# A change to a kernel

A Trainium2 kernel in raw Bass. Each change is traced through the code before it is run; then its result is given, and at the end why.

## The kernel

This version passes the check below. Lines that stand in the diff are not repeated here, as marked.

~~~python
from contextlib import ExitStack
# ... lines 2 to 7 stand in the diff
ACT = mybir.ActivationFunctionType
AX = mybir.AxisListType
P = 128
FIELDS = 32
DIM = 32
MAPS = 128
GROUPS = 4
PER_GROUP = DIM // GROUPS
HALF = PER_GROUP // 2
COLS = HALF * P
HQ, HI = 8, 4
# ... lines 19 to 25 stand in the diff
    B = ids.shape[0]
    TILES = B // P
    STRIPS = TILES * 2 * GROUPS
    CTX = dense_t.shape[0]
    N1, N2 = w_top1.shape[1], w_top2.shape[1]
    M1, M2 = N1 // P, N2 // P
    x_rows = nc.dram_tensor("x_rows", [STRIPS, 2 * FIELDS, COLS], F32).ap()
    cur0_rows = nc.dram_tensor("cur0_rows", [2, MAPS, COLS], F32).ap()
    with ExitStack() as ctx:
        def sb(name, shape, dt=F32):
            return ctx.enter_context(nc.sbuf_tensor(name, shape, dt))
        def psum(name, shape):
            return ctx.enter_context(nc.psum_tensor(name, shape, F32))
# ... lines 39 to 71 stand in the diff
        ps_top = psum("ps_top", [P, 2, COLS])
        ids_in = sem("ids_in")
# ... lines 74 to 121 stand in the diff
                sp.wait_ge(cur0_stored, (a + 1) * DMA)
                rows = cur0_rows[s].rearrange("(q j) c -> q (j c)", j=MJ)
                sp.dma_start(
                    cur0_rep[:, s].rearrange("p j c -> p (j c)"),
                    rows.unsqueeze(0).to_broadcast([HQ, MQ, MJ * COLS]),
                ).then_inc(cur0_rep_in[s], DMA)
# ... lines 128 to 232 stand in the diff
                                     bias=bt1[:, m:m + 1]).then_inc(top_act, 1)
            for m in range(M2):
                act.wait_ge(top_sum, M1 + m + 1)
                nc.scalar.activation(h2[:, m, :], ps_top[:, m % 2, 0:B], ACT.Relu,
                                     bias=bt2[:, m:m + 1]).then_inc(top_act, 1)
            act.wait_ge(top_sum, M1 + M2 + 1)
# ... lines 239 to 361 stand in the diff
                    pe.wait_ge(top_act, m - 1)
# ... lines 363 to 369 stand in the diff
                    last = nc.tensor.matmul(ps_top[:, m % 2, 0:B], wt2[:, k, m * P:(m + 1) * P], h1[:, k, :],
                                            start=(k == 0), stop=(k == M1 - 1))
                last.then_inc(top_sum, 1)
            pe.wait_ge(top_act, M1 + M2)
            for k in range(M2):
                last = nc.tensor.matmul(ps_top[0:1, 0, 0:B], wt3[:, k:k + 1], h2[:, k, :],
                                        start=(k == 0), stop=(k == M2 - 1))
            last.then_inc(top_sum, 1)
def kernel(**inputs):
    import numpy as np
    import concourse.bacc as bacc
    from concourse.bass_utils import run_bass_kernel_spmd
    nc = bacc.Bacc("TRN2", target_bir_lowering=False, num_devices=1)
    arrays = {}
    def dram_in(name, a):
        a = np.ascontiguousarray(a)
        arrays[name] = a
        return nc.dram_tensor(name, a.shape, mybir.dt.from_np(a.dtype), kind="ExternalInput").ap()
    filter_0 = np.asarray(inputs["L0_rec_filter_0"]).reshape(FIELDS, FIELDS, MAPS)
    dense_t = dram_in("dense_t", np.asarray(inputs["dense_ctx"]).T)
    ids = dram_in("ids_in", inputs["ids"])
    tables = [dram_in(f"tbl_{f}", inputs[f"tbl_{f}"]) for f in range(FIELDS)]
    top = [dram_in(n, inputs[n]) for n in ("W_top1", "b_top1", "W_top2", "b_top2", "W_top3")]
    w0_wide = dram_in("w0_wide", np.concatenate([filter_0, filter_0], axis=1))
    w0_tall = dram_in("w0_tall", np.concatenate([filter_0, filter_0], axis=0))
    w1 = dram_in("w1", inputs["L0_rec_filter_1"])
    identity = dram_in("identity", np.eye(P, dtype=np.float32))
    out = nc.dram_tensor("y", (inputs["ids"].shape[0], 1), F32, kind="ExternalOutput").ap()
    build_cin_tower(nc, dense_t, ids, tables, *top, w0_wide, w0_tall, w1, identity, out)
    r = run_bass_kernel_spmd(nc, [arrays], core_ids=[0])
    return r.results[0]["y"]
~~~

## The check

Each version is built for the chip and then run in the instruction-level simulator with its race detector on. The run must end, and the outputs must be finite and agree with the reference within bounds. A version can fail by a data race, a semaphore race, a deadlock, NaN or inf, wrong values, a read of memory that it has not written, or a refusal by the build. The simulator fills memory that was never written with NaN and refuses most reads of bytes that still belong to an earlier tile.

## Change 1, to the kernel above

~~~diff
--- before.py
+++ after.py
@@ -2,6 +2,7 @@
 import concourse.bass as bass
 from concourse import mybir
 F32 = mybir.dt.float32
+F32R = mybir.dt.float32r
 I32 = mybir.dt.int32
 U32 = mybir.dt.uint32
 ALU = mybir.AluOpType
@@ -19,7 +20,11 @@
 MQ, MJ = 16, 8
 SHIFTS = 16
 ST = 4
-RING = 4
+NJ = 5
+CJ = MJ - NJ
+NATIVE = NJ + 1
+ORDER = [("n", 0), ("c", 0), ("n", 1), ("c", 1), ("n", 2), ("c", 2), ("n", 3), ("n", 4)]
+RING = 3
 DMA = 16
 def build_cin_tower(nc: bass.Bass, dense_t, ids, tables, w_top1, b_top1, w_top2, b_top2, w_top3,
                     w0_wide, w0_tall, w1, identity, out):
@@ -39,33 +44,41 @@
         def sem(name):
             return ctx.enter_context(nc.semaphore(name))
         ids_sb = sb("ids_sb", [P, TILES, FIELDS], I32)
-        emb = sb("emb", [P, TILES, FIELDS, DIM])
+        emb = sb("emb", [P, TILES * FIELDS * DIM])
         ident = sb("ident", [P, P])
         xt = sb("xt", [P, 2, COLS])
         w0 = sb("w0", [P, ST, MAPS])
-        w0_last = sb("w0_last", [SHIFTS, MAPS])
-        w1_sb = sb("w1_sb", [P, HI, MJ, MAPS])
-        x_shift = sb("x_shift", [P, 2, ST, COLS])
-        x_four = sb("x_four", [P, 2, COLS])
-        x_far = sb("x_far", [SHIFTS, 2, COLS])
+        w0_far = sb("w0_far", [3 * FIELDS, MAPS], F32R)
+        w1_sb = sb("w1_sb", [P, HI, NJ, MAPS])
+        w1_hi = sb("w1_hi", [P, HI, CJ, MAPS], F32R)
+        w1_lo = sb("w1_lo", [P, HI, CJ, MAPS], F32R)
+        x_shift = sb("x_shift", [P, ST, COLS])
+        x_four = sb("x_four", [P, COLS])
+        x_far = sb("x_far", [3 * FIELDS, COLS])
         x_rep = sb("x_rep", [P, 2, HI, COLS])
         cur0 = sb("cur0", [P, 2, COLS])
+        cur1 = sb("cur1", [P, 2, COLS])
         cur0_rep = sb("cur0_rep", [P, 2, MJ, COLS])
-        z0 = sb("z0", [P, ST, COLS])
-        z0_last = sb("z0_last", [SHIFTS, COLS])
-        z1 = sb("z1", [P, RING, HI, COLS])
-        acc = sb("acc", [P, 2, TILES, COLS])
-        pooled = sb("pooled", [P, 2, B])
-        ctx_sb = sb("ctx_sb", [CTX, B])
-        wt1 = sb("wt1", [P, 2, N1])
-        wt1_ctx = sb("wt1_ctx", [CTX, N1])
-        wt2 = sb("wt2", [P, M1, N2])
+        z = sb("z", [P, RING, HI, COLS])
+        z_whole = sb("z_whole", [P, HI, COLS])
+        z_hi = sb("z_hi", [P, 2, HI, COLS], F32R)
+        z_lo = sb("z_lo", [P, 2, HI, COLS], F32R)
+        far_whole = sb("far_whole", [3 * FIELDS, COLS])
+        far = sb("far", [3 * FIELDS, COLS], F32R)
+        acc = sb("acc", [P, 2, COLS])
+        zero = sb("zero", [P, 1])
         wt3 = sb("wt3", [P, M2])
         bt1 = sb("bt1", [P, M1])
         bt2 = sb("bt2", [P, M2])
-        w0a, w0b = z1[:, 0, :, 0:MAPS], z1[:, 1, :, 0:MAPS]
-        w0a_last, w0b_last = z1[0:SHIFTS, 2, 0, 0:MAPS], z1[0:SHIFTS, 2, 1, 0:MAPS]
-        h1, h2, y_sb = z1[:, 0, 0:M1, 0:B], z1[:, 1, 0:M2, 0:B], z1[0:1, 2, 0, 0:B]
+        w0a, w0b = z[:, 1, :, 0:MAPS], z[:, 2, :, 0:MAPS]
+        w0_far_raw = z[0:3 * FIELDS, 0, 0, 0:MAPS]
+        w1_raw = z_whole[:, :, 0:CJ * MAPS].rearrange("p i (j n) -> p i j n", n=MAPS)
+        h1, h2, y_sb = z[:, 0, 0:M1, 0:B], z[:, 1, 0:M2, 0:B], z[0:1, 2, 0, 0:B]
+        pooled = emb[:, 0:2 * B].rearrange("p (l b) -> p l b", l=2)
+        wt1 = emb[:, 2 * B:2 * B + 2 * N1].rearrange("p (k n) -> p k n", k=2)
+        wt2 = emb[:, 2 * B + 2 * N1:2 * B + 2 * N1 + M1 * N2].rearrange("p (k n) -> p k n", k=M1)
+        at = 2 * B + 2 * N1 + M1 * N2
+        wt1_ctx, ctx_sb = emb[0:CTX, at:at + N1], emb[0:CTX, at + N1:at + N1 + B]
         ps_x = psum("ps_x", [P, 2, COLS])
         ps0 = psum("ps0", [P, 2, COLS])
         ps1 = psum("ps1", [P, 2, COLS])
@@ -74,48 +87,103 @@
         ident_in = sem("ident_in")
         w0_in = sem("w0_in")
         w1_in = sem("w1_in")
+        w1_raw_in = sem("w1_raw_in")
         top_in = sem("top_in")
         gathered = [sem(f"gathered{t}") for t in range(TILES)]
-        w0_ready = sem("w0_ready")
+        w_high = sem("w_high")
+        w_ready = sem("w_ready")
         x_turned = sem("x_turned")
         x_copied = sem("x_copied")
         x_stored = [sem(f"x_stored{s}") for s in range(2)]
-        shift_in = [sem(f"shift_in{s}") for s in range(2)]
+        shift_in = sem("shift_in")
         rep_in = [sem(f"rep_in{s}") for s in range(2)]
         cur0_rep_in = [sem(f"cur0_rep_in{s}") for s in range(2)]
-        z0_ready = sem("z0_ready")
+        z_ready = sem("z_ready")
+        z_used = sem("z_used")
+        whole_ready = sem("whole_ready")
+        hi_ready = sem("hi_ready")
+        lo_ready = sem("lo_ready")
+        halves_used = sem("halves_used")
+        far_whole_ready = sem("far_whole_ready")
+        far_hi_ready = sem("far_hi_ready")
+        far_ready = sem("far_ready")
         l0_done = sem("l0_done")
         cur0_ready = sem("cur0_ready")
         cur0_stored = sem("cur0_stored")
-        z1_ready = sem("z1_ready")
-        z1_used = sem("z1_used")
+        cur1_ready = sem("cur1_ready")
         acc0_done = sem("acc0_done")
         acc1_done = sem("acc1_done")
-        acc_zeroed = sem("acc_zeroed")
-        pooled_ready = sem("pooled_ready")
+        zeroed = sem("zeroed")
+        folded = sem("folded")
         top_sum = sem("top_sum")
         top_act = sem("top_act")
         y_stored = sem("y_stored")
+        W0_DMAS = 2 * SHIFTS // ST + 1
+        TOP_DMAS = 7
+        SHIFT_DMAS = 3
+        TURN_STEP = 3
+        def z_index(a, k):
+            return NATIVE * (a - 1) + 1 + k
         block = ctx.enter_context(nc.Block())
         @block.gpsimd
         def _(pool):
-            pool.wait_ge(ids_in, DMA)
-            for t in range(TILES):
+            def gather(t):
+                tile = emb[:, t * FIELDS * DIM:(t + 1) * FIELDS * DIM].rearrange("p (f d) -> p f d", d=DIM)
                 for f in range(FIELDS):
                     nc.gpsimd.indirect_dma_start(
-                        out=emb[:, t, f, :], out_offset=None, in_=tables[f],
+                        out=tile[:, f, :], out_offset=None, in_=tables[f],
                         in_offset=bass.IndirectOffsetOnAxis(
                             ap=ids_sb[:, t, f:f + 1].bitcast(U32), axis=0),
                     ).then_inc(gathered[t], DMA)
+            def add(layer, a, r):
+                cur, ready, done = ((cur0, cur0_ready, acc0_done), (cur1, cur1_ready, acc1_done))[layer]
+                pool.wait_ge(ready, a + 1)
+                if r == 0:
+                    nc.gpsimd.tensor_tensor(acc[:, layer, :], cur[:, 0, :], zero[:].to_broadcast([P, COLS]),
+                                            ALU.add).then_inc(done, 1)
+                else:
+                    pool.wait_ge(done, a)
+                    nc.gpsimd.tensor_tensor(acc[:, layer, :], acc[:, layer, :], cur[:, r % 2, :],
+                                            ALU.add).then_inc(done, 1)
+            def fold(t):
+                pool.wait_ge(acc0_done, 2 * GROUPS * (t + 1))
+                pool.wait_ge(acc1_done, 2 * GROUPS * (t + 1))
+                nc.gpsimd.tensor_tensor(acc[:, :, 0:2 * P], acc[:, :, 0:2 * P], acc[:, :, 2 * P:4 * P],
+                                        ALU.add).then_inc(folded, 1)
+                pool.wait_ge(folded, 2 * t + 1)
+                nc.gpsimd.tensor_tensor(pooled[:, :, bass.ds(t * P, P)], acc[:, :, 0:P], acc[:, :, P:2 * P],
+                                        ALU.add).then_inc(folded, 1)
+                pool.wait_ge(folded, 2 * t + 2)
+            nc.gpsimd.memset(zero[:], 0.0).then_inc(zeroed, 1)
+            pool.wait_ge(ids_in, DMA)
+            gather(0)
+            gather(1)
+            pool.wait_ge(zeroed, 1)
+            add(0, 0, 0)
+            add(0, 1, 1)
+            gather(2)
+            gather(3)
+            add(1, 0, 0)
+            add(1, 1, 1)
+            for r in range(2, 2 * GROUPS):
+                add(0, r, r)
+                add(1, r, r)
+            pool.wait_ge(x_turned, 2 * TILES)
+            fold(0)
+            with pool.Fori(1, TILES) as t:
+                for r in range(2 * GROUPS):
+                    add(0, 2 * GROUPS * t + r, r)
+                    add(1, 2 * GROUPS * t + r, r)
+                fold(t)
         @block.sync
         def _(sp):
-            def store_x(half_tile, s):
+            def store_x(half_tile):
+                s = half_tile % 2
                 sp.wait_ge(x_copied, half_tile + 1)
+                strips = x_rows[half_tile * GROUPS:(half_tile + 1) * GROUPS]
                 for twice in range(2):
-                    for g in range(GROUPS):
-                        sp.dma_start(
-                            x_rows[half_tile * GROUPS + g, twice * FIELDS:(twice + 1) * FIELDS, :],
-                            xt[g:P:GROUPS, s, :]).then_inc(x_stored[s], DMA)
+                    sp.dma_start(strips[:, twice * FIELDS:(twice + 1) * FIELDS, :].rearrange("g f c -> f g c"),
+                                 xt[:, s, :]).then_inc(x_stored[s], DMA)
             def copy_cur0(a, s):
                 sp.wait_ge(cur0_ready, a + 1)
                 sp.dma_start(cur0_rows[s], cur0[:, s, :]).then_inc(cur0_stored, DMA)
@@ -128,105 +196,129 @@
             sp.dma_start(ids_sb[:], ids.rearrange("(t p) f -> p t f", p=P)).then_inc(ids_in, DMA)
             sp.dma_start(ident[:], identity).then_inc(ident_in, DMA)
             for sq in range(SHIFTS // ST):
-                for a, src in ((w0a, w0_wide), (w0b, w0_tall)):
-                    wide = src is w0_wide
-                    step_h = (2 * FIELDS + 1) if wide else (FIELDS + 1)
-                    step_s = 1 if wide else FIELDS
+                for a, src, step_h, step_s in ((w0a, w0_wide, 2 * FIELDS + 1, 1),
+                                               (w0b, w0_tall, FIELDS + 1, FIELDS)):
                     sp.dma_start(
                         a[sq * FIELDS:(sq + 1) * FIELDS],
                         bass.AP(src.tensor, ST * sq * step_s * MAPS,
                                 [[step_h * MAPS, FIELDS], [step_s * MAPS, ST], [1, MAPS]]),
                     ).then_inc(w0_in, DMA)
-            for a, src, step_h, step_s in ((w0a_last, w0_wide, 2 * FIELDS + 1, 1),
-                                           (w0b_last, w0_tall, FIELDS + 1, FIELDS)):
-                sp.dma_start(a, bass.AP(src.tensor, SHIFTS * step_s * MAPS,
-                                           [[step_h * MAPS, SHIFTS], [1, MAPS]])).then_inc(w0_in, DMA)
+            sp.dma_start(w0_far_raw, bass.AP(w0_wide.tensor, SHIFTS * MAPS,
+                                             [[0, 3], [(2 * FIELDS + 1) * MAPS, FIELDS], [1, MAPS]]),
+                         ).then_inc(w0_in, DMA)
             w1_v = w1.rearrange("o (hq i mq jm) n -> (o hq) mq i (jm n)", hq=HQ, i=HI, mq=MQ)
             for hq in range(HQ):
-                sp.dma_start(w1_sb[hq * MQ:(hq + 1) * MQ].rearrange("p i j n -> p i (j n)"),
-                             w1_v[hq]).then_inc(w1_in, DMA)
-            store_x(0, 0)
-            store_x(1, 1)
-            copy_cur0(0, 0)
-            copy_cur0(1, 1)
-            with sp.Fori(0, 2) as k:
-                copy_cur0(2 * k + 2, 0)
-                copy_cur0(2 * k + 3, 1)
-            for half_tile in range(2, 2 * TILES):
-                store_x(half_tile, half_tile % 2)
-            sp.dma_start(ctx_sb[:], dense_t).then_inc(top_in, DMA)
-            sp.dma_start(wt1[:], w_top1[0:2 * P].rearrange("(k p) n -> p k n", p=P)).then_inc(top_in, DMA)
-            sp.dma_start(wt1_ctx[:], w_top1[2 * P:2 * P + CTX]).then_inc(top_in, DMA)
-            sp.dma_start(wt2[:], w_top2.rearrange("(k p) n -> p k n", p=P)).then_inc(top_in, DMA)
+                rows = slice(hq * MQ, (hq + 1) * MQ)
+                sp.dma_start(w1_raw[rows].rearrange("p i j n -> p i (j n)"),
+                             w1_v[hq, :, :, NJ * MAPS:]).then_inc(w1_raw_in, DMA)
+                sp.dma_start(w1_sb[rows].rearrange("p i j n -> p i (j n)"),
+                             w1_v[hq, :, :, 0:NJ * MAPS]).then_inc(w1_in, DMA)
+            store_x(0)
+            store_x(1)
+            for a in range(TURN_STEP + TILES):
+                if a > TURN_STEP:
+                    store_x(2 * (a - TURN_STEP))
+                    store_x(2 * (a - TURN_STEP) + 1)
+                copy_cur0(a, a % 2)
+            sp.wait_ge(x_turned, 2 * TILES)
+            sp.dma_start(ctx_sb, dense_t).then_inc(top_in, DMA)
+            sp.dma_start(wt1, w_top1[0:2 * P].rearrange("(k p) n -> p k n", p=P)).then_inc(top_in, DMA)
+            sp.dma_start(wt1_ctx, w_top1[2 * P:2 * P + CTX]).then_inc(top_in, DMA)
+            sp.dma_start(wt2, w_top2.rearrange("(k p) n -> p k n", p=P)).then_inc(top_in, DMA)
             with nc.allow_non_contiguous_dma(reason="a few hundred bias and column words"):
                 sp.dma_start(wt3[:], w_top3.rearrange("(k p) o -> p (k o)", p=P)).then_inc(top_in, DMA)
                 sp.dma_start(bt1[:], b_top1.rearrange("(k p) -> p k", p=P)).then_inc(top_in, DMA)
                 sp.dma_start(bt2[:], b_top2.rearrange("(k p) -> p k", p=P)).then_inc(top_in, DMA)
-            with sp.Fori(3, STRIPS // 2) as k:
-                copy_cur0(2 * k, 0)
+            with sp.Fori(3, STRIPS // 2 - 1) as k:
                 copy_cur0(2 * k + 1, 1)
+                copy_cur0(2 * k + 2, 0)
+            copy_cur0(STRIPS - 1, 1)
             sp.wait_ge(top_act, M1 + M2 + 1)
             sp.dma_start(out.rearrange("b o -> o b"), y_sb).then_inc(y_stored, DMA)
             sp.wait_ge(y_stored, DMA)
         @block.scalar
         def _(act):
-            def wait_stored(s, fillings):
-                act.wait_ge(x_stored[s], fillings * 2 * GROUPS * DMA)
-            def copy_x(t, s, first):
-                act.wait_ge(x_turned, 2 * t + s + 1)
+            def copy_x(t):
+                for s in range(2):
+                    act.wait_ge(x_turned, 2 * t + s + 1)
+                    if t > 0:
+                        act.wait_ge(x_stored[s], t * 2 * DMA)
+                    nc.scalar.copy(xt[:, s, :], ps_x[:, s, :]).then_inc(x_copied, 1)
+            def load_shift(a):
+                first = x_rows[bass.ds(a, 1), 0:1, :].rearrange("o f c -> (o f) c")
+                act.dma_start(x_shift[:].rearrange("p t c -> p (t c)"),
+                              bass.AP(first.tensor, first.offset,
+                                      [[ST * COLS, SHIFTS // ST], [COLS, FIELDS], [1, ST * COLS]]),
+                              ).then_inc(shift_in, DMA)
+                act.dma_start(x_four[:], bass.AP(first.tensor, first.offset,
+                                                 [[0, SHIFTS // ST], [COLS, FIELDS], [1, COLS]]),
+                              ).then_inc(shift_in, DMA)
+                act.dma_start(x_far[:], bass.AP(first.tensor, first.offset + SHIFTS * COLS,
+                                                [[0, 3], [COLS, FIELDS], [1, COLS]]),
+                              ).then_inc(shift_in, DMA)
+            def load_rep(a, s):
+                first = x_rows[bass.ds(a, 1), 0:1, :].rearrange("o f c -> (o f) c")
+                act.dma_start(x_rep[:, s].rearrange("p i c -> p (i c)"),
+                              bass.AP(first.tensor, first.offset,
+                                      [[HI * COLS, HQ], [0, MQ], [1, HI * COLS]])).then_inc(rep_in[s], DMA)
+            def high_half(c, sc, k, first):
+                g, slot = CJ * c + k, (CJ * sc + k) % 2
+                act.wait_ge(whole_ready, g + 1)
+                if not (first and k < 2):
+                    act.wait_ge(halves_used, g - 1)
+                nc.scalar.copy(z_hi[:, slot], z_whole[:]).then_inc(hi_ready, 1)
+            def take_cur1(c, s, first):
+                act.wait_ge(z_used, z_index(c + 1, NJ) + 1)
                 if not first:
-                    wait_stored(s, t)
-                nc.scalar.copy(xt[:, s, :], ps_x[:, s, :]).then_inc(x_copied, 1)
-            def load_shift(a, s):
-                rows = bass.ds(a, 1)
-                src = x_rows[rows]
-                for sq in range(SHIFTS // ST):
-                    lo = x_rows[rows, ST * sq:ST * sq + 1, :].rearrange("o f c -> (o f) c")
-                    run = bass.AP(lo.tensor, lo.offset, [[COLS, FIELDS], [1, ST * COLS]])
-                    act.dma_start(x_shift[sq * FIELDS:(sq + 1) * FIELDS, s].rearrange("p t c -> p (t c)"),
-                                  run).then_inc(shift_in[s], DMA)
-                act.dma_start(x_four[:, s, :], src[:, 0:FIELDS, :].to_broadcast(
-                    [SHIFTS // ST, FIELDS, COLS])).then_inc(shift_in[s], DMA)
-                act.dma_start(x_far[:, s, :], src[:, SHIFTS:FIELDS, :].rearrange(
-                    "o f c -> (o f) c")).then_inc(shift_in[s], DMA)
-            def load_rep(a, s):
-                lo = x_rows[bass.ds(a, 1), 0:1, :].rearrange("o f c -> (o f) c")
-                act.dma_start(x_rep[:, s].rearrange("p i c -> p (i c)"),
-                              bass.AP(lo.tensor, lo.offset,
-                                      [[HI * COLS, HQ], [0, MQ], [1, HI * COLS]])).then_inc(rep_in[s], DMA)
-            def step(a, s, next_shift=True, first=False):
-                if next_shift:
-                    act.wait_ge(z0_ready, a + 1)
-                    load_shift(a + 2, s)
-                if not first:
-                    act.wait_ge(z1_ready, (a - 1) * MJ)
+                    act.wait_ge(acc1_done, c - 1)
+                nc.scalar.activation(cur1[:, s, :], ps1[:, s, :], ACT.Relu).then_inc(cur1_ready, 1)
+            def step(a, s):
+                early = a if isinstance(a, int) else TURN_STEP + TILES
+                act.wait_ge(far_whole_ready, a + 1)
+                if early < STRIPS - 1:
+                    load_shift(a + 1)
+                if early > 0:
+                    act.wait_ge(l0_done, a)
+                nc.scalar.copy(far[:], far_whole[:]).then_inc(far_hi_ready, 1)
+                if early >= 2:
+                    act.wait_ge(z_ready, z_index(a - 1, NJ) + 1)
+                load_rep(a, s)
+                if early >= 2:
+                    take_cur1(a - 2, s, first=early < 4)
+                if early >= 1:
+                    high_half(a - 1, 1 - s, 0, first=early == 1)
+                act.wait_ge(l0_done, a + 1)
+                if early >= 2:
                     act.wait_ge(cur0_stored, (a - 1) * DMA)
                     act.wait_ge(acc0_done, a - 1)
-                load_rep(a, s)
-                act.wait_ge(l0_done, a + 1)
                 nc.scalar.activation(cur0[:, s, :], ps0[:, s, :], ACT.Relu).then_inc(cur0_ready, 1)
-            copy_x(0, 0, True)
-            copy_x(0, 1, True)
-            wait_stored(0, 1)
-            wait_stored(1, 1)
-            load_shift(0, 0)
-            load_shift(1, 1)
-            step(0, 0, first=True)
-            step(1, 1, first=True)
-            with act.Fori(0, 2) as k:
+                if early >= 1:
+                    for k in range(1, CJ):
+                        high_half(a - 1, 1 - s, k, first=early == 1)
+            act.wait_ge(w0_in, W0_DMAS * DMA)
+            nc.scalar.copy(w0_far[:], w0_far_raw).then_inc(w_high, 1)
+            act.wait_ge(w1_raw_in, HQ * DMA)
+            nc.scalar.copy(w1_hi[:], w1_raw).then_inc(w_high, 1)
+            copy_x(0)
+            act.wait_ge(x_stored[0], 2 * DMA)
+            load_shift(0)
+            for a in range(TURN_STEP + TILES):
+                if a > TURN_STEP:
+                    copy_x(a - TURN_STEP)
+                if a == TURN_STEP:
+                    act.wait_ge(x_stored[1], 2 * DMA)
+                step(a, a % 2)
+            for s in range(2):
+                act.wait_ge(x_stored[s], TILES * 2 * DMA)
+            with act.Fori(3, STRIPS // 2 - 1) as k:
+                step(2 * k + 1, 1)
                 step(2 * k + 2, 0)
-                step(2 * k + 3, 1)
-            with act.Fori(1, TILES) as t:
-                copy_x(t, 0, False)
-                copy_x(t, 1, False)
-            wait_stored(0, TILES)
-            wait_stored(1, TILES)
-            with act.Fori(3, STRIPS // 2 - 1) as k:
-                step(2 * k, 0)
-                step(2 * k + 1, 1)
-            step(STRIPS - 2, 0, next_shift=False)
-            step(STRIPS - 1, 1, next_shift=False)
-            act.wait_ge(top_in, 7 * DMA)
+            step(STRIPS - 1, 1)
+            take_cur1(STRIPS - 2, 0, first=False)
+            for k in range(CJ):
+                high_half(STRIPS - 1, 1, k, first=False)
+            take_cur1(STRIPS - 1, 1, first=False)
+            act.wait_ge(top_in, TOP_DMAS * DMA)
             for m in range(M1):
                 act.wait_ge(top_sum, m + 1)
                 nc.scalar.activation(h1[:, m, :], ps_top[:, m % 2, 0:B], ACT.Relu,
@@ -239,123 +331,139 @@
             nc.scalar.copy(y_sb, ps_top[0:1, 0, 0:B]).then_inc(top_act, 1)
         @block.vector
         def _(dve):
-            def layer1_products(a, s, turn, first=False):
-                dve.wait_ge(shift_in[s], (turn + 1) * (SHIFTS // ST + 2) * DMA)
+            def layer1_products(a, first=False):
+                dve.wait_ge(shift_in, (a + 1) * SHIFT_DMAS * DMA)
+                slot = 0 if first else z_index(1, 0) % RING
+                if not first and not (isinstance(a, int) and z_index(a, 0) < RING):
+                    dve.wait_ge(z_used, z_index(a, 0) - RING + 1)
+                nc.vector.tensor_tensor(
+                    z[:, slot], x_shift[:], x_four[:].unsqueeze(1).to_broadcast([P, ST, COLS]),
+                    ALU.mult).then_inc(z_ready, 1)
                 if not first:
-                    dve.wait_ge(l0_done, a)
-                nc.vector.tensor_tensor(
-                    z0[:], x_shift[:, s], x_four[:, s].unsqueeze(1).to_broadcast([P, ST, COLS]), ALU.mult)
-                nc.vector.tensor_tensor(z0_last[:], x_four[0:SHIFTS, s], x_far[:, s],
-                                        ALU.mult).then_inc(z0_ready, 1)
-            def layer2_product(c, s, j, first=False):
-                if not (first and j < RING):
-                    dve.wait_ge(z1_used, c * MJ + j - RING + 1)
-                nc.vector.tensor_tensor(
-                    z1[:, j % RING], x_rep[:, s], cur0_rep[:, s, j].unsqueeze(1).to_broadcast([P, HI, COLS]),
-                    ALU.mult).then_inc(z1_ready, 1)
-            def add_layer(layer, c, s, done, ready):
-                dve.wait_ge(ready, c + 1 if layer == 0 else (c + 1) * MJ)
-                dve.wait_ge(done, c)
-                tile = acc[:, layer, bass.ds(c // (2 * GROUPS), 1), :].rearrange("p o c -> p (o c)")
-                src = (cur0 if layer == 0 else ps1)[:, s, :]
-                nc.vector.scalar_tensor_tensor(out=tile, in0=src, scalar=0.0, in1=tile,
-                                               op0=ALU.max, op1=ALU.add).then_inc(done, 1)
-            def step(a, s, turn, first=False, last=False):
+                    dve.wait_ge(far_ready, a)
+                nc.vector.tensor_tensor(far_whole[:], x_four[0:3 * FIELDS], x_far[:],
+                                        ALU.mult).then_inc(far_whole_ready, 1)
+            def far_low_half(a):
+                dve.wait_ge(far_hi_ready, a + 1)
+                low = slice(2 * FIELDS, 3 * FIELDS)
+                nc.vector.tensor_tensor(far[low], far_whole[low], far[low], ALU.subtract).then_inc(far_ready, 1)
+            def product(into, c, sc, j):
+                return nc.vector.tensor_tensor(
+                    into, x_rep[:, sc], cur0_rep[:, sc, j].unsqueeze(1).to_broadcast([P, HI, COLS]), ALU.mult)
+            def low_half(c, sc, k):
+                slot = (CJ * sc + k) % 2
+                dve.wait_ge(hi_ready, CJ * c + k + 1)
+                nc.vector.tensor_tensor(z_lo[:, slot], z_whole[:], z_hi[:, slot],
+                                        ALU.subtract).then_inc(lo_ready, 1)
+            def step(a, s, turn, last=False):
                 if not last:
-                    layer1_products(a, s, turn)
+                    layer1_products(a)
+                c, sc = a - 1, 1 - s
                 turn_c = turn if s == 1 else turn - 1
-                c, sc = a - 1, 1 - s
                 dve.wait_ge(rep_in[sc], (turn_c + 1) * DMA)
                 dve.wait_ge(cur0_rep_in[sc], (turn_c + 1) * DMA)
-                for j in range(MJ):
-                    layer2_product(c, sc, j, first)
-                    if j == RING and not first:
-                        add_layer(1, a - 2, s, acc1_done, z1_used)
-                    if j == RING + 1 and not last:
-                        add_layer(0, a, s, acc0_done, cur0_ready)
-            nc.vector.memset(acc[:], 0.0).then_inc(acc_zeroed, 1)
-            dve.wait_ge(w0_in, (2 * SHIFTS // ST + 2) * DMA)
-            nc.vector.memset(w0b[0:FIELDS, 0, :], 0.0).then_inc(acc_zeroed, 1)
-            dve.wait_ge(acc_zeroed, 2)
-            nc.vector.tensor_tensor(w0[:], w0a, w0b, ALU.add).then_inc(w0_ready, 1)
-            nc.vector.tensor_tensor(w0_last[:], w0a_last, w0b_last, ALU.add).then_inc(w0_ready, 1)
-            layer1_products(0, 0, 0, first=True)
-            dve.wait_ge(cur0_ready, 1)
-            nc.vector.tensor_copy(acc[:, 0, 0, :], cur0[:, 0, :]).then_inc(acc0_done, 1)
-            step(1, 1, 0, first=True)
+                owed = None
+                for kind, k in ORDER:
+                    if kind == "n":
+                        idx = z_index(a, k + 1)
+                        if not (isinstance(a, int) and idx < RING):
+                            dve.wait_ge(z_used, idx - RING + 1)
+                        product(z[:, z_index(1, k + 1) % RING], c, sc, k).then_inc(z_ready, 1)
+                        if k == 0 and not last:
+                            far_low_half(a)
+                        if owed is not None:
+                            low_half(c, sc, owed)
+                            owed = None
+                    else:
+                        if not (isinstance(c, int) and c == 0 and k == 0):
+                            dve.wait_ge(lo_ready, CJ * c + k)
+                        product(z_whole[:], c, sc, NJ + k).then_inc(whole_ready, 1)
+                        owed = k
+            dve.wait_ge(w0_in, W0_DMAS * DMA)
+            nc.vector.memset(w0b[0:FIELDS, 0, :], 0.0).then_inc(w_ready, 1)
+            dve.wait_ge(w_ready, 1)
+            nc.vector.tensor_tensor(w0[:], w0a, w0b, ALU.add).then_inc(w_ready, 1)
+            dve.wait_ge(w_high, 1)
+            low = slice(FIELDS, 2 * FIELDS)
+            nc.vector.tensor_tensor(w0_far[low], w0_far_raw[low], w0_far[low],
+                                    ALU.subtract).then_inc(w_ready, 1)
+            dve.wait_ge(w_high, 2)
+            nc.vector.tensor_tensor(w1_lo[:], w1_raw, w1_hi[:], ALU.subtract).then_inc(w_ready, 1)
+            dve.wait_ge(w_ready, 4)
+            layer1_products(0, first=True)
+            far_low_half(0)
+            step(1, 1, 0)
             with dve.Fori(1, STRIPS // 2) as k:
                 step(2 * k, 0, k)
                 step(2 * k + 1, 1, k)
             step(STRIPS, 0, STRIPS // 2, last=True)
-            add_layer(1, STRIPS - 1, 1, acc1_done, z1_used)
-            dve.wait_ge(acc0_done, STRIPS)
-            dve.wait_ge(acc1_done, STRIPS)
-            for layer in range(2):
-                nc.vector.tensor_reduce(
-                    pooled[:, layer, :].rearrange("p (t b) -> p t b", b=P),
-                    acc[:, layer].rearrange("p t (d b) -> p t b d", b=P), AX.X,
-                    ALU.add).then_inc(pooled_ready, 1)
         @block.tensor
         def _(pe):
-            def turn_x(half_tile):
-                t, half = half_tile // 2, half_tile % 2
-                src = emb[:, t].rearrange("p f (g e) -> p e (f g)", g=GROUPS)
-                if half_tile >= 2:
-                    pe.wait_ge(x_copied, half_tile - 1)
-                for e in range(HALF):
-                    last = nc.tensor.transpose(ps_x[:, half, e * P:(e + 1) * P],
-                                               src[:, half * HALF + e], ident[:])
-                last.then_inc(x_turned, 1)
-            def layer1(a, s, first=False):
-                pe.wait_ge(z0_ready, a + 1)
-                if not first:
+            def turn_x(t):
+                pe.wait_ge(gathered[t], FIELDS * DMA)
+                src = emb[:, t * FIELDS * DIM:(t + 1) * FIELDS * DIM].rearrange(
+                    "p (fg e) -> p e fg", e=PER_GROUP)
+                for half in range(2):
+                    if t > 0:
+                        pe.wait_ge(x_copied, 2 * t + half - 1)
+                    for e in range(HALF):
+                        last = nc.tensor.transpose(ps_x[:, half, e * P:(e + 1) * P],
+                                                   src[:, half * HALF + e], ident[:])
+                    last.then_inc(x_turned, 1)
+            def layer1(a, s):
+                early = a if isinstance(a, int) else STRIPS
+                slot = 0 if early == 0 else z_index(1, 0) % RING
+                pe.wait_ge(z_ready, z_index(a, 0) + 1 if early else 1)
+                if early >= 2:
                     pe.wait_ge(cur0_ready, a - 1)
                 for t in range(ST):
-                    nc.tensor.matmul(ps0[:, s, :], w0[:, t, :], z0[:, t, :], start=(t == 0), stop=False)
-                nc.tensor.matmul(ps0[:, s, :], w0_last[:], z0_last[:], start=False,
+                    last = nc.tensor.matmul(ps0[:, s, :], w0[:, t, :], z[:, slot, t, :], start=(t == 0),
+                                            stop=False)
+                last.then_inc(z_used, 1)
+                pe.wait_ge(far_ready, a + 1)
+                nc.tensor.matmul(ps0[:, s, :], w0_far[:], far[:], start=False,
                                  stop=True).then_inc(l0_done, 1)
-            def layer2(c, s, first=False):
-                if not first:
-                    pe.wait_ge(acc1_done, c - 1)
-                for j in range(MJ):
-                    pe.wait_ge(z1_ready, c * MJ + j + 1)
-                    for i in range(HI):
-                        last = nc.tensor.matmul(ps1[:, s, :], w1_sb[:, i, j, :], z1[:, j % RING, i, :],
-                                                start=(j == 0 and i == 0), stop=(j == MJ - 1 and i == HI - 1))
-                    last.then_inc(z1_used, 1)
-            def half_pair(k):
-                layer1(2 * k + 1, 1)
-                layer2(2 * k, 0)
-            def pair(k):
-                half_pair(k)
-                layer1(2 * k + 2, 0)
-                layer2(2 * k + 1, 1)
+            def layer2(c, s):
+                if not isinstance(c, int) or c >= 2:
+                    pe.wait_ge(cur1_ready, c - 1)
+                begun = False
+                for kind, k in ORDER:
+                    if kind == "n":
+                        pe.wait_ge(z_ready, z_index(c + 1, k + 1) + 1)
+                        slot = z_index(1, k + 1) % RING
+                        for i in range(HI):
+                            final = (kind, k) == ORDER[-1] and i == HI - 1
+                            last = nc.tensor.matmul(ps1[:, s, :], w1_sb[:, i, k, :], z[:, slot, i, :],
+                                                    start=not begun, stop=final)
+                            begun = True
+                        last.then_inc(z_used, 1)
+                    else:
+                        pe.wait_ge(lo_ready, CJ * c + k + 1)
+                        slot = (CJ * s + k) % 2
+                        for i in range(HI):
+                            for w, half in ((w1_lo, z_hi), (w1_hi, z_hi), (w1_hi, z_lo)):
+                                last = nc.tensor.matmul(ps1[:, s, :], w[:, i, k, :], half[:, slot, i, :],
+                                                        start=False, stop=False)
+                        last.then_inc(halves_used, 1)
+            def step(a, s):
+                layer1(a, s)
+                layer2(a - 1, 1 - s)
             pe.wait_ge(ident_in, DMA)
-            pe.wait_ge(gathered[0], FIELDS * DMA)
             turn_x(0)
-            turn_x(1)
-            pe.wait_ge(w0_ready, 2)
-            layer1(0, 0, first=True)
+            pe.wait_ge(w_ready, 4)
+            layer1(0, 0)
             pe.wait_ge(w1_in, HQ * DMA)
-            layer1(1, 1, first=True)
-            layer2(0, 0, first=True)
-            layer1(2, 0)
-            layer2(1, 1, first=True)
-            pair(1)
-            half_pair(2)
-            for t in range(1, TILES):
-                pe.wait_ge(gathered[t], FIELDS * DMA)
-                turn_x(2 * t)
-                turn_x(2 * t + 1)
-            layer1(6, 0)
-            layer2(5, 1)
+            for a in range(1, TURN_STEP + TILES):
+                if a > TURN_STEP:
+                    turn_x(a - TURN_STEP)
+                step(a, a % 2)
             with pe.Fori(3, STRIPS // 2 - 1) as k:
-                pair(k)
-            layer1(STRIPS - 1, 1)
-            layer2(STRIPS - 2, 0)
+                step(2 * k + 1, 1)
+                step(2 * k + 2, 0)
+            step(STRIPS - 1, 1)
             layer2(STRIPS - 1, 1)
-            pe.wait_ge(top_in, 7 * DMA)
-            pe.wait_ge(pooled_ready, 2)
+            pe.wait_ge(top_in, TOP_DMAS * DMA)
+            pe.wait_ge(folded, 2 * TILES)
             for m in range(M1):
                 cols = slice(m * P, (m + 1) * P)
                 if m >= 2:
@@ -363,7 +471,7 @@
                 bank = ps_top[:, m % 2, 0:B]
                 nc.tensor.matmul(bank, wt1[:, 0, cols], pooled[:, 0, :], start=True, stop=False)
                 nc.tensor.matmul(bank, wt1[:, 1, cols], pooled[:, 1, :], start=False, stop=False)
-                nc.tensor.matmul(bank, wt1_ctx[:, cols], ctx_sb[:], start=False, stop=True).then_inc(top_sum, 1)
+                nc.tensor.matmul(bank, wt1_ctx[:, cols], ctx_sb, start=False, stop=True).then_inc(top_sum, 1)
             for m in range(M2):
                 pe.wait_ge(top_act, M1)
                 for k in range(M1):
~~~

### Trace

1. Hunks in order.
- Imports and constants: F32R, NJ=5, CJ=3, NATIVE=6, ORDER, RING 4→3.
- Buffers: `z` is a 3-slot ring shared by both layers. `z_whole`, `z_hi`, `z_lo`, `far_whole`, `far`, `cur1` and `zero` are new. `x_shift`, `x_four` and `x_far` become single. `pooled`, `wt1`, `wt2`, `wt1_ctx` and `ctx_sb` become views of `emb`.
- Semaphores: `z_ready`/`z_used` count ring items through `z_index`. The hi/lo, far, `folded` and `w_ready` counters are new.
- Pool now accumulates and folds. SP stores x in 2 DMAs per half tile and copies cur0. ACT makes high halves, cur0 and cur1. DVE makes products and low halves. PE consumes them.

2. Sizes. `gather(0)` to `gather(3)` give TILES=4, so B=512 and STRIPS=32. COLS=512, HI=4. Large buffers in bytes per partition: emb 16384, xt 4096, w0 2048, w1_sb 10240, w1_hi and w1_lo 12288, x_shift/x_four/x_far 12288, x_rep 16384, cur0 and cur1 8192, cur0_rep 32768, z 24576, z_whole 8192, z_hi and z_lo 32768, far pair 4096, acc 4096, and about 1.6 KB of others. That is about 190,000, against the roughly 208 KiB usable that the Trainium skill gives for trn2. Space is not the problem.

3. Start-up aliases. `w0a`, `w0b` and `w0_far_raw` lie in z slots 1, 2 and 0; `w1_raw` lies in `z_whole`. Could a product overwrite them early? ACT's copies raise `w_high` to 2, DVE's four setup operations raise `w_ready` to 4, and `dve.wait_ge(w_ready, 4)` precedes `layer1_products(0, first=True)`. The aliases are dead by then.

4. Far term. `w0_far` rows 0-31, 32-63 and 64-95 hold high, low, high; `far` holds high, high, low. The contraction gives the three leading split products. The weight offset `SHIFTS * MAPS` with step 65·MAPS selects (h, h+16) for all 32 h, and x_far starts at row 16 of the doubled rows, ending at row 47. The arithmetic is right. The slices start at 32 and 64, with both inputs in the same quadrant.

5. Reuse of `far` and the shift buffers. ACT rewrites `far` after `l0_done >= a`; `far_whole` is rewritten after `far_ready >= a`, which follows ACT's read of it through `far_hi_ready`. `load_shift(a + 1)` follows `far_whole_ready >= a+1`, the later of the two DVE reads. `shift_in` has three DMAs outstanding and is waited at (a+1)·48 before the next three begin. No overlap appears.

6. Compensated slots. g=3c+k and slot (3·sc+k)%2 equal g%2, since sc has c's parity. ACT waits `halves_used >= g-1`, so item g-2 is consumed. DVE rewrites `z_whole` after `lo_ready >= g`, and that low half itself waited for ACT's high copy. Clean.

7. emb aliases. SP's top loads and `fold(0)` both wait `x_turned >= 8`, which all transposes reach before PE's step 6. Nothing in emb is read as embeddings afterwards. N1 and N2 are not printed, so the exact extent is not checked.

8. Pool ordering. `add(1, r, r)` needs `cur1_ready` r+1 from ACT step r+2, which needs `acc0_done` r+1 from the preceding `add(0, r, r)`. No cycle appears there. `fold(0)` needs strip 7 of layer two, given in ACT step 9, while ACT step 9 needs only `acc0_done` 8. This also advances.

9. x turning. PE's `turn_x(1)` at a=4 needs `x_copied` 1 and 2, given by `copy_x(0)`. ACT's `copy_x(1)` needs `x_stored` 32 = 2·16. SP issues `store_x(2)` before `copy_cur0(4)`, and ACT copies before its step 4. The orders agree.

10. Ring counters, first trips. `layer1_products(0)` is index 0. Step 1 makes z_index(1,0)=1 and natives 2 to 6, so `z_ready` stands at 7. Step 2 starts at 7. After step a the count is 6a+1, which matches `z_index(a, 5) + 1`. Slots run 1, 2, 0, 1, 2, 0. A writer waits `z_used >= idx-2`, the use of idx-3. Middle trip a=10: layer 1 is 55, natives 56 to 60, count 61, and z_index(10,5)+1=61.

11. Ring counters, last trip. DVE calls `step(STRIPS, 0, STRIPS // 2, last=True)`. With `if not last: layer1_products(a)`, index z_index(32,0)=187 is never produced. Does any later formula allow for that gap? Before this step `z_ready` is 6·31+1=187. The five natives carry it to 192.

12. PE's `layer2(STRIPS - 1, 1)` has c=31 and waits `pe.wait_ge(z_ready, z_index(c + 1, k + 1) + 1)`. For k=0 that is 6·31+1+1+1=189, while native 0 leaves 188. DVE's native 1 waits `z_used >= 187`, which is met, and raises 189, so PE is merely one product late. Native 2 waits 188, native 3 waits 189, native 4 waits 190; PE's uses of natives 0, 1 and 2 give those. The compensated products between them have waits of their own only on the hi/lo counters.

13. For k=4 PE waits for z_index(32,5)+1=193. Total increments of `z_ready`: 32 layer-1 products (a=0 to 31) and 5·32=160 natives, 192 in all. No other printed instruction increments it; `far_whole` and `z_whole` products use their own semaphores. The wait can never be met.

14. Is the loop trip count misjudged? DVE: step 1, Fori(1,16) covers 2 to 31, then 32. PE: steps 1 to 6, Fori(3,15) covers 7 to 30, then 31, then `layer2(31)`. The gap does not depend on TILES. ACT has the same excess: `take_cur1(STRIPS - 1, ...)` waits `z_used >= 193`, where at most 32+160=192 uses exist.

15. Consequence. PE stops before the last native group of strip 31, cur1 of strip 31 is not produced, Pool waits in `add(1, 31, 7)`, `folded` and `top_sum` stall, and SP waits on `top_act`.

16. Weighing. No race or illegal read was found earlier in the run, and the split arithmetic holds. The skipped layer-1 index leaves the final waits one above the reachable count on every schedule, so a deadlock at the tail is forecast.

Verdict before the run: it deadlocks (chance of passing: 4 in 100).

### Result

The version deadlocked.

~~~text
DeadlockException: Deadlock detected!
simulate(): machine quiescent with 21 timeline(s) still parked — deadlock:
  The program has branches, so an instruction said to be still to come may never run.
  Core 0: PE is stuck at I-2082 (Matmult, kernel.py:436): z_ready (Sem121) is 192 and must be >= 193. Everything found on this core that adds to it has run; DVE I-1251 (TensorTensor, kernel.py:351) is the last in program order.
  Core 0: DVE is stuck at I-2125 (EventSemaphore, just after kernel.py:351): barrier_Pool_Activation_PE_DVE_SP_release (Sem97) is 0 and must be >= 1. PL I-2130 (EventSemaphore) would add 4, but comes 14 instructions after I-559, where PL is stuck.
  Core 0: ACT is stuck at I-1036 (EventSemaphore, just before kernel.py:274): z_used (Sem122) is 191 and must be >= 193. PE I-2085 (Matmult, kernel.py:436) would add 1, but comes 3 instructions after I-2082, where PE is stuck.
  Core 0: PL is stuck at I-559 (EventSemaphore, just before kernel.py:146): cur1_ready (Sem133) is 31 and must be >= 32. ACT I-1037 (Activation, kernel.py:274) would add 1, but comes 1 instruction after I-1036, where ACT is stuck.
  Core 0: SP is stuck at I-704 (DMACopy,
~~~

## Trying a fix

Steps 13 and 14: PE's `z_ready` 192 against 193, and ACT's `z_used` wait for 193, include skipped index 187. PE and ACT need waits one lower for trip `STRIPS`. Changing `z_index` itself would let DVE overwrite item 185 at `z_used` 185, before its use.

~~~diff
--- before.py
+++ after.py
@@ -125,4 +125,7 @@
         def z_index(a, k):
             return NATIVE * (a - 1) + 1 + k
+        def z_count(a, k):
+            skipped = 1 if isinstance(a, int) and a == STRIPS else 0
+            return z_index(a, k) + 1 - skipped
         block = ctx.enter_context(nc.Block())
         @block.gpsimd
@@ -269,5 +272,5 @@
                 nc.scalar.copy(z_hi[:, slot], z_whole[:]).then_inc(hi_ready, 1)
             def take_cur1(c, s, first):
-                act.wait_ge(z_used, z_index(c + 1, NJ) + 1)
+                act.wait_ge(z_used, z_count(c + 1, NJ))
                 if not first:
                     act.wait_ge(acc1_done, c - 1)
@@ -430,5 +433,5 @@
                 for kind, k in ORDER:
                     if kind == "n":
-                        pe.wait_ge(z_ready, z_index(c + 1, k + 1) + 1)
+                        pe.wait_ge(z_ready, z_count(c + 1, k + 1))
                         slot = z_index(1, k + 1) % RING
                         for i in range(HI):
~~~

PE's last five waits become 188 to 192, exactly the counts after each native product, and ACT's last becomes 192. DVE keeps waits 186 to 190: the first two protect items 185 and 186, and the others are met by PE's uses of natives 0 to 2. Loop trips keep their counts, and no buffer grows. The remaining risk is in the top layers and the output values, which the deadlock hid. Chance of passing: 88 in 100.

The patched version passed the check.

The run confirms that with both tail waits one lower the program ends and the outputs agree; the patched version was not run on a chip. It cures the fault and keeps the shared ring. DVE's last three native waits, 188 to 190, stay later than their slots need (185, 188 and 189). The warning above about changing `z_index` holds only while the slots stay at `z_index(1, k + 1)`. The two waits were not tested separately.

## Why change 1 failed

The deciding rule is arithmetic in the code: a wait for more than the sum of all increments cannot end. Before the change layer 1 counted on `z0_ready` and layer 2 on `z1_ready`, so the last step could skip layer 1 without moving layer 2's total. A chip would hang too; the Trainium skill's page on debugging hangs names unsatisfiable semaphore waits as a cause. No chip run is shown.

The trace in hindsight. The forecast was right. Steps 11 to 13 decided it, and step 14 found the matching excess on ACT's side.

Step 8 is false where it says "ACT step 9 needs only `acc0_done` 8": `take_cur1(7, ...)` in that step also waits `acc1_done` >= 6, as well as `z_used`, and the step waits `cur0_stored` too. Pool can supply 6 before `fold(0)`, so its conclusion holds.

Step 7 left the extent of the `emb` views open, since N1 and N2 are not printed; the patched version keeps those views and passes.

To carry over. When two kinds of product share one ring counter and the last peeled step omits one kind, total the increments by hand and compare them with the largest final wait on every engine, consumers of `z_used` included.
